# A change to a kernel

A Trainium2 kernel in raw Bass. Each change is traced through the code before it is run; then its result is given, and at the end why.

## The inputs

From the reference program:

~~~python
kernel_name = 'mk_cond_seq_d2_seqx_r8_b1f871'
~~~

The reference program's inputs, by name, type and shape:

~~~text
x: float32 [2, 512, 128]
cond_1024: float32 [2, 128]
L0_cond_norm1_w: float32 [128]
L0_cond_film1_w: float32 [128, 256]
L0_cond_film1_b: float32 [256]
L0_cond_q_w: float32 [128, 128]
L0_cond_q_b: float32 [128]
L0_cond_k_w: float32 [128, 128]
L0_cond_k_b: float32 [128]
L0_cond_v_w: float32 [128, 128]
L0_cond_v_b: float32 [128]
L0_cond_proj_w: float32 [128, 128]
L0_cond_proj_b: float32 [128]
L0_cond_norm2_w: float32 [128]
L0_cond_film2_w: float32 [128, 256]
L0_cond_film2_b: float32 [256]
L0_cond_mlp_w1: float32 [128, 512]
L0_cond_mlp_b1: float32 [512]
L0_cond_mlp_w2: float32 [512, 128]
L0_cond_mlp_b2: float32 [128]
L1_cond_W_ada: float32 [128, 128]
L1_cond_b_ada: float32 [128]
L1_cond_ln1_g: float32 [128]
L1_cond_ln1_b: float32 [128]
L1_cond_Wqkv: float32 [3072, 128]
L1_cond_qn_g: float32 [64]
L1_cond_qn_b: float32 [64]
L1_cond_kn_g: float32 [64]
L1_cond_kn_b: float32 [64]
L1_cond_Wout: float32 [128, 1024]
L1_cond_mlp_g: float32 [128]
L1_cond_mlp_b: float32 [128]
L1_cond_Wgate: float32 [8, 128]
L1_cond_fc1s: float32 [8, 512, 128]
L1_cond_b1s: float32 [8, 512]
L1_cond_fc2s: float32 [8, 128, 512]
L1_cond_b2s: float32 [8, 128]
~~~

## The kernel

This version passes the check below. Parts that the changes do not touch are left out, as marked.

~~~python
from contextlib import ExitStack
import concourse.bass as bass
from concourse import mybir
P = 128
F32 = mybir.dt.float32
F32R = mybir.dt.float32r
BF16 = mybir.dt.bfloat16
I32 = mybir.dt.int32
ALU = mybir.AluOpType
ACT = mybir.ActivationFunctionType
AX = mybir.AxisListType.X
BYTES = {F32: 4, F32R: 4, BF16: 2, I32: 4}
# ... lines 13 to 25 left out
def film_attention_then_expert_choice(
# ... lines 27 to 30 left out
    B, N, D = x.shape
    TOK = B * N
    TC = TOK // P
    NC = N // P
    HD = qn_g.shape[0]
# ... lines 36 to 40 left out
    E, DD, _ = fc1s.shape
    CAP = TOK // E
    DC = DD // P
    UNITS = H * B
# ... lines 45 to 52 left out
    assert D == P and CAP == P and B == 2 and NC == 4 and HD == 64 and HC == DC == 4 and E == 8
    ctx = ExitStack()
    with ctx:
        class Area:
            def __init__(self, start):
                self.at = start
            def __call__(self, name, shape, dt=F32):
                size = BYTES[dt]
                for n in shape[1:]:
                    size *= n
                t = nc.alloc_sbuf_tensor_at(name, shape, dt, offset=self.at)
                self.at += (size + 31) // 32 * 32
                return t
        def sem(name):
            return ctx.enter_context(nc.semaphore(name))
        pair0 = ctx.enter_context(nc.psum_tensor("pair0", [P, 2, 512], F32))
        bank = [pair0[:, 0, :], pair0[:, 1, :]]
        bank += [ctx.enter_context(nc.psum_tensor(f"bank{i}", [P, 512], F32)) for i in range(2, 6)]
        pair = ctx.enter_context(nc.psum_tensor("pair", [P, 2, 512], F32))
        bank += [pair[:, 0, :], pair[:, 1, :]]
        keep = Area((nc.sbuf_base + 31) // 32 * 32)
        ident = keep("ident", [P, P])
# ... lines 75 to 81 left out
        affine = keep("affine", [P, 3, 2, B])
        silu = keep("silu", [P, 3, B])
        x_att = keep("x_att", [P, TC, D])
# ... lines 85 to 91 left out
        area_start = keep.at
        early = Area(area_start)
        x_in = early("x_in", [P, TC, D])
        h_T = early("h_T", [P, TOK])
        h_hi = early("h_hi", [P, TOK], F32R)
        h_lo = early("h_lo", [P, TOK], F32R)
# ... lines 98 to 101 left out
        qT0 = early("qT0", [P, TOK])
        kT0 = early("kT0", [P, TOK])
        v0 = early("v0", [P, TC, D])
        oT0 = early("oT0", [P, TOK])
        u0 = Area(mlp_start)("u0", [P, HC, TOK])
        x_mid = early("x_mid", [P, TC, D])
        p0 = early("p0", [P, 2, N])
# ... lines 109 to 127 left out
        experts = Area(fc_start)
# ... lines 129 to 131 left out
        fc2_T = experts("fc2_T", [P, E, DC, D])
        b2_all = experts("b2_all", [P, E, D])
        loop = Area(max(early.at, experts.at))
        wqkv_raw = Area(loop.at)("wqkv_raw", [P, WC, D])
# ... lines 136 to 139 left out
        qk_sq = loop("qk_sq", [P, NC, 2, HD])
        qk_ss = loop("qk_ss", [P, NC, 2])
        qk_ms = loop("qk_ms", [P, NC, 2])
        qk_rstd = loop("qk_rstd", [P, NC, 2])
        qk_n = loop("qk_n", [P, 2, NC, 2, HD])
        v_new = loop("v_new", [P, 2, NC, D])
        v_s = loop("v_s", [P, PER, NC, D])
        kq32 = loop("kq32", [P, 2, N // 2])
        q_s = loop("q_s", [P, 2, 2, N], F32R)
        k_s = loop("k_s", [P, 2, 2, N], F32R)
        k_low = loop("k_low", [P, 2, 2, N], F32R)
        negmax = loop("negmax", [P, 4])
        probs = loop("probs", [P, 2, N])
        probs_T = loop("probs_T", [P, 2, NC, P])
        row_sum = loop("row_sum", [P, 2, NC])
        o_rec = loop("o_rec", [P, NC])
        moe = Area(loop2_start)
        moe2 = Area(w_start)
        onehot = moe("onehot", [P, TC, E, CAP], F32R)
        onehot_T = moe("onehot_T", [P, E, TOK], F32R)
        tn = moe2("tn", [P, TC, D])
        tn_hi = moe2("tn_hi", [P, TC, D], F32R)
# ... lines 162 to 172 stand in the diff
        gate_x = moe("gate_x", [P, TC, E])
        gate_m = moe("gate_m", [P, 2, TC])
        gate_r = moe("gate_r", [P, TC, E, 2], F32R)
        at_least = moe("at_least", [P, TC, CANDS, E], BF16)
        above = moe("above", [P, TC, E], BF16)
        ties = moe("ties", [P, TC, E], BF16)
        taken = moe("taken", [P, TC, E], BF16)
        rank = moe("rank", [P, TC, E])
        slot_of = moe("slot_of", [P, TC, E])
        need = moe("need", [P, E])
        thr = moe("thr", [P, E], I32)
        digit = moe("digit", [P, E], I32)
        cand = moe("cand", [P, CANDS, E], I32)
        next_offset = moe("next_offset", [P, CANDS, E], I32)
        hit = moe("hit", [P, CANDS, E])
        next_base = moe("next_base", [P, CANDS, E], I32)
        offset = moe("offset", [P, 2, CANDS, E])
        w_rows = Area(area_start + 20 * E * D)("w_rows", [E, 2, N])
        w_slot = moe("w_slot", [P, E])
        early_in, late_in, film1_in, film2_in, wada_in, x_loaded, qkv_in, bcast_in, mlp_in, wqkv_in, wout_in, fc_in = (
            sem(n) for n in ("early_in", "late_in", "film1_in", "film2_in", "wada_in", "x_loaded", "qkv_in", "bcast_in", "mlp_in",
                             "wqkv_in", "wout_in", "fc_in"))
        proj_in = sem("proj_in")
        consts = sem("consts")
        act_step, dve_step, pool_step = sem("act_step"), sem("dve_step"), sem("pool_step")
        cols_T, cols_ready, cond_exp, silu_ready, film1_done, ada_done, affine_ready = (
            sem(n) for n in ("cols_T", "cols_ready", "cond_exp", "silu_ready", "film1_done",
                             "ada_done", "affine_ready"))
        norm_in, norm_sq, norm_ss, norm_rstd, norm_done, norm_T, h_act, h_dve, h_split = (
            sem(n) for n in ("norm_in", "norm_sq", "norm_ss", "norm_rstd", "norm_done", "norm_T",
                             "h_act", "h_dve", "h_split"))
        xpb_ready, xmb_ready = sem("xpb_ready"), sem("xmb_ready")
        qkv0_done, q0_ready, k0_ready, v0_ready = (
            sem(n) for n in ("qkv0_done", "q0_ready", "k0_ready", "v0_ready"))
        s0_done, max0_done, exp0_done, p0_ready, pT0_done, pT0_copied, o0_done, o0_copied, proj0_done, mid_ready = (
            sem(n) for n in ("s0_done", "max0_done", "exp0_done", "p0_ready", "pT0_done", "pT0_copied",
                             "o0_done", "o0_copied", "proj0_done", "mid_ready"))
        u0_done, gelu0_done, y0_done = sem("u0_done"), sem("gelu0_done"), sem("y0_done")
        wT_done, wT_copied, w_summed, w_centred, w_split = (
            sem(n) for n in ("wT_done", "wT_copied", "w_summed", "w_centred", "w_split"))
        qkv_done, sq_done, ss_done, rstd_done, normed, v_taken, v_placed = (
            sem(n) for n in ("qkv_done", "sq_done", "ss_done", "rstd_done", "normed", "v_taken", "v_placed"))
        kqT_done, kq_affine, highs_done, lows_done, q_hi_moved, split_done, o_normed = (
            sem(n) for n in ("kqT_done", "kq_affine", "highs_done", "lows_done", "q_hi_moved", "split_done",
                             "o_normed"))
        o_rec_done = sem("o_rec_done")
        sq_summed = sem("sq_summed")
        scores_done, max_done, exp_done, probsT_done, probs_copied, pv_done = (
            sem(n) for n in ("scores_done", "max_done", "exp_done", "probsT_done", "probs_copied", "pv_done"))
        xaT_done, xaT_act, xaT_dve, logits_done, logits_sub, gate_exp, gate_ready = (
            sem(n) for n in ("xaT_done", "xaT_act", "xaT_dve", "logits_done", "logits_sub", "gate_exp",
                             "gate_ready"))
        tn_means, tn_centred, tn_ss, tn_split = (
            sem(n) for n in ("tn_means", "tn_centred", "tn_ss", "tn_split"))
        digit_step, cmp_done, count_done = sem("digit_step"), sem("cmp_done"), sem("count_done")
        masks_ready, ranks_done, taken_ready, slots_done, slots_ready, hot_dve, hot_pool, gate_split = (
            sem(n) for n in ("masks_ready", "ranks_done", "taken_ready", "slots_done", "slots_ready",
                             "hot_dve", "hot_pool", "gate_split"))
        fcT_done, fcT_copied = sem("fcT_done"), sem("fcT_copied")
        xg_done, xg_ready, wslot_done, wslot_ready, hotT_done, hotT_copied = (
# ... lines 233 to 239 stand in the diff
        def in_banks(p):
            two = pair0 if isinstance(p, int) and p == 1 else pair
            return two[:, :, :].rearrange("p a (c w) -> p (a c) w", c=2)
        def piece_at(t, p_in, lo=0, hi=P):
            half = p_in % 2 * (N // 2)
            return t[lo:hi, p_in // 2 % 2, :, half:half + N // 2]
        def group_unused(p, p_in):
            return 4 * (p - 2) if p_in % 2 == 0 else 4 * (p - 3)
        def attended(b):
            return UNITS - (B - 1 - b) * PER // B
        POOL_HEADS = H * 3 // 4
        QK_BANKS, WOUT_BANKS, V_BANKS = 2 * KC // 4, KC // 4, H // 4
        W_BANKS = QK_BANKS + WOUT_BANKS + V_BANKS
        def col(name, i=0):
            return cols[:, ROWS[name][0] + i:ROWS[name][0] + i + 1]
        as_row = lambda v: v.rearrange("(a d) -> a d", d=P)
        late_at = lambda name: ROWS[name][0] - EARLY
        early_loads = [(early_rows[ROWS[name][0]:ROWS[name][0] + ROWS[name][1], :], src) for name, src in (
            ("cond", cond), ("norm1_w", as_row(norm1_w)), ("film1_b", as_row(film1_b)), ("q_b", as_row(q_b)),
            ("k_b", as_row(k_b)))]
        late_loads = [(late_rows[late_at(name):late_at(name) + ROWS[name][1], :], src) for name, src in (
            ("norm2_w", as_row(norm2_w)), ("film2_b", as_row(film2_b)),
# ... lines 262 to 264 left out
        for name, halves in (("kq_g", (kn_g, qn_g)), ("kq_b", (kn_b, qn_b))):
            r = late_at(name)
            for half, v in enumerate(halves):
                late_loads.append((late_rows[r:r + 1, half * HD:half * HD + HD], v.rearrange("(a d) -> a d", a=1)))
        block = ctx.enter_context(nc.Block())
        @block.sync
        def _(sp):
            for dst, src in early_loads:
                sp.dma_start(dst, src).then_inc(early_in, 16)
            sp.dma_start(film1[:, :], film1_w).then_inc(film1_in, 16)
            for t, src in ((wq0, q_w), (wk0, k_w), (wv0, v_w)):
                sp.dma_start(t[:, :], src).then_inc(qkv_in, 16)
            for t, src in ((vb0, v_b), (pb0, proj_b), (mb0, mlp_b2)):
                sp.dma_start(t[:, :], src.rearrange("(a d) -> a d", a=1).to_broadcast([P, D]))\
                  .then_inc(bcast_in, 16)
            sp.dma_start(wada[:, :], W_ada).then_inc(wada_in, 16)
            for dst, src in late_loads:
                sp.dma_start(dst, src).then_inc(late_in, 16)
            sp.dma_start(film2[:, :], film2_w).then_inc(film2_in, 16)
            sp.dma_start(wp0[:, :], proj_w).then_inc(proj_in, 16)
            sp.dma_start(w10[:, :], mlp_w1).then_inc(mlp_in, 16)
            sp.dma_start(w20[:, :, :], mlp_w2.rearrange("(c p) d -> p c d", p=P)).then_inc(mlp_in, 16)
            sp.dma_start(wout[:, :], Wout).then_inc(wout_in, 16)
            sp.dma_start(wgate[:, :], Wgate).then_inc(wout_in, 16)
            sp.wait_ge(qkv_done, 1)
            sp.wait_ge(h_split, 2)
            sp.wait_ge(w_split, 3)
            sp.dma_start(fc1_raw[:, :, :, :], fc1s.rearrange("e (c p) d -> p e c d", p=P)).then_inc(fc_in, 16)
# ... lines 293 to 299 stand in the diff
        @block.gpsimd
        def _(pool):
            steps = [0]
            def link(ins):
                steps[0] += 1
                ins.then_inc(pool_step, 1)
                pool.wait_ge(pool_step, steps[0])
            link(pool.memset(ident[:, :], 0.0))
            pool.affine_select(out=ident[:, :], in_=ident[:, :], compare_op=ALU.not_equal, fill=1.0, base=0,
                               pattern=[[-1, P]], channel_multiplier=1).then_inc(consts, 1)
            pool.memset(minus_half[:, :], -0.5).then_inc(consts, 1)
            link(pool.memset(ones_bf[:, :], 1.0))
            pool.affine_select(out=before_bf[:, :], in_=ones_bf[:, :], compare_op=ALU.is_gt, fill=0.0, base=0,
                               pattern=[[1, P]], channel_multiplier=-1).then_inc(consts, 1)
            pool.iota(iota_row[:, :], [[1, P]], base=0, channel_multiplier=0,
                      allow_small_or_imprecise_dtypes=True).then_inc(consts, 1)
            pool.wait_ge(consts, 4)
            link(pool.memset(k_low[HD:P, :, :, :].bitcast(F32), 0.0))
            pool.wait_ge(consts, 2)
            def norm_scale(k, b, eps):
                pool.wait_ge(norm_ss, 2 * k + b + 1)
                at = slice(b * NC, b * NC + NC)
                link(pool.tensor_scalar(meansq[:, at], sumsq[:, at], 1.0 / D, eps, ALU.mult, ALU.add))
# ... lines 323 to 329 left out
            pool.tensor_tensor(x_in[:, :, :], x_in[:, :, :], bias(pb0), ALU.add).then_inc(xpb_ready, 1)
# ... lines 331 to 333 left out
            pool.tensor_tensor(x_mid[:, :, :], x_mid[:, :, :], bias(mb0), ALU.add).then_inc(xmb_ready, 1)
            pool.wait_ge(w_summed, 1)
            for t in range(2):
                at = slice(t * HD, t * HD + HD)
                last = pool.tensor_tensor(w_all[:, :, at], w_all[:, :, at],
                                          spread(wmean[:, :, t], [P, H, HD]), ALU.add)
            last.then_inc(w_centred, 1)
            pool.wait_ge(w_centred, 2)
            def weights_low(lo, hi):
                pool.tensor_tensor(w_lo[:, lo:hi, :], w_all[:, lo:hi, :], w_hi[:, lo:hi, :].bitcast(F32),
                                   ALU.subtract).then_inc(w_split, 1)
# ... lines 345 to 355 left out
            def piece_low(p, p_in, scales_before):
# ... lines 357 to 359 left out
                for lo, dst in ((HD, q_s), (0, k_low)):
                    hi = lo + HD
                    pool.tensor_tensor(piece_at(dst, p_in, lo, hi), kq32[lo:hi, :, :],
                                       piece_at(k_s, p_in, lo, hi).bitcast(F32), ALU.subtract)\
# ... lines 364 to 380 left out
            for b in range(B):
                at = slice(b * NC, b * NC + NC)
                pool.wait_ge(tn_means, NC * (b + 1))
                pool.tensor_tensor(tn[:, at, :], x_att[:, at, :], spread(centre[:, at], [P, NC, D]), ALU.add)\
                    .then_inc(tn_centred, 1)
            pool.wait_ge(tn_ss, TC)
            link(pool.tensor_scalar(meansq[:, :], sumsq[:, :], 1.0 / D, EPS1, ALU.mult, ALU.add))
            link(pool.tensor_tensor(rstd[:, :], meansq[:, :], minus_half[:, :], ALU.pow))
            link(pool.tensor_tensor(tn[:, :, :], tn[:, :, :], spread(rstd[:, :], [P, TC, D]), ALU.mult))
            link(pool.tensor_copy(tn_hi[:, :, :], tn[:, :, :]))
            pool.tensor_tensor(tn_lo[:, :, :], tn[:, :, :], tn_hi[:, :, :].bitcast(F32), ALU.subtract)\
# ... lines 392 to 399 left out
        def _(act):
# ... lines 401 to 409 left out
            act.activation(silu[:, 0, :], cols[:, 0:B], ACT.Exp, scale=-1.0).then_inc(cond_exp, 1)
            def into_h(k):
# ... lines 412 to 414 left out
                act.activation(h_T[:, 0:N], bank[1][:, :], ACT.Identity, bias=affine[:, k, 1, 0:1],
                               scale=affine[:, k, 0, 0:1]).then_inc(h_act, 1)
            into_h(0)
            for b in range(B):
                act.wait_ge(qkv0_done, 3 * b + 2)
                act.activation(kT0[:, b * N:b * N + N], bank[5 + b][:, :], ACT.Identity, bias=col("k_b"))\
                   .then_inc(k0_ready, 1)
            def turned0(g):
                act.wait_ge(pT0_done, g + 1)
                wait(act, o0_done, g - 1)
                act.activation(pT0[:, g % 2, :, :].rearrange("p c n -> p (c n)"), bank[3 + g % 2][:, :],
                               ACT.Copy).then_inc(pT0_copied, 1)
# ... lines 427 to 435 left out
            for b in range(B):
                act.wait_ge(mid_ready, b + 1)
                square(x_mid, b)
            def copy_weights(n):
                act.wait_ge(wT_done, n + 1)
                src = bank[5 + n % 3]
                if n < QK_BANKS:
                    t, h0 = (1, 0)[n * 4 // KC], n * 8 % H
                    act.activation(w_all[:, h0:h0 + 8, t * HD:t * HD + HD],
                                   src[:, :].rearrange("p (h d) -> p h d", d=HD), ACT.Copy)\
                       .then_inc(wT_copied, 1)
                elif n < QK_BANKS + WOUT_BANKS:
                    m = n - QK_BANKS
                    act.activation(wout_T[:, 4 * m:4 * m + 4, :].rearrange("p c d -> p (c d)"), src[:, :],
                                   ACT.Copy).then_inc(wT_copied, 1)
                else:
# ... lines 452 to 454 left out
                    act.activation(heads[:, m % 2, :, :],
                                   src[:, :].rearrange("p (h d) -> p h d", d=D), ACT.Copy)\
# ... lines 457 to 460 left out
            for n in range(B * HC):
                b, c = n // HC, n % HC
                act.wait_ge(u0_done, n + 1)
                act.activation(u0[:, c, b * N:b * N + N], bank[3 + n % 2][:, :], ACT.Gelu,
# ... lines 465 to 467 left out
                if n == V_BANKS:
                    act.wait_ge(wT_done, W_BANKS + 1)
                    act.activation(wgate_T[:, :], bank[6][:, 0:E], ACT.Copy).then_inc(wT_copied, 1)
# ... lines 471 to 477 left out
            def piece_in(p, p_in):
# ... lines 479 to 484 left out
                act.activation(v_new[:, p_in % 2, :, :], qkv[:, :, 2 * HD:2 * HD + D], ACT.Copy)\
                   .then_inc(v_taken, 1)
            def piece_place(p, p_in):
# ... lines 488 to 490 left out
                act.activation(v_s[:, heads:heads + 2, chunks:chunks + 2, :],
                               v_new[:, p_in % 2, :, :].rearrange("p (c h) d -> p h c d", h=2), ACT.Copy)\
# ... lines 493 to 505 left out
            def copy_probs(g, c):
                wait(act, probsT_done, g + 1)
                wait(act, pv_done, g - 1)
                act.activation(probs_T[:, c % 2, :, :].rearrange("p c n -> p (c n)"), bank[2 + c % 2][:, :],
                               ACT.Copy).then_inc(probs_copied, 1)
# ... lines 511 to 537 left out
            for b in range(B):
                act.wait_ge(o_normed, attended(b))
                for t in range(b * NC, b * NC + NC):
                    act.activation(tn_sq[:, t, :], x_att[:, t, :], ACT.Identity, scale=-1.0 / D,
                                   accum_out=centre[:, t:t + 1]).then_inc(tn_means, 1)
                if b == 0:
                    act.wait_ge(xaT_done, 1)
                    act.activation(xa_T[:, 0:N], bank[6], ACT.Copy).then_inc(xaT_act, 1)
# ... lines 546 to 551 left out
                act.activation(tn_sq[:, t, :], tn[:, t, :], ACT.Square, accum_out=sumsq[:, t:t + 1])\
                   .then_inc(tn_ss, 1)
            for n in range(2 * E):
                act.wait_ge(fcT_done, n + 1)
                dst = fc1_T[:, n, :] if n < E else fc2_T[:, n - E, :, :].rearrange("p c d -> p (c d)")
                act.activation(dst, bank[1 + n % 4][:, :], ACT.Copy).then_inc(fcT_copied, 1)
            for c in range(TC):
                if c == TC - 1:
                    for q in range(2):
                        act.wait_ge(xg_done, q + 1)
                        act.activation(xg[:, 4 * q:4 * q + 4, :].rearrange("p e n -> p (e n)"),
                                       bank[1 + q][:, :], ACT.Identity, bias=col("mlp_b"),
                                       scale=col("mlp_g")).then_inc(xg_ready, 1)
                for q in range(2):
                    act.wait_ge(hotT_done, 2 * c + q + 1)
                    act.activation(onehot_T[:, 4 * q:4 * q + 4, c * P:c * P + P],
                                   bank[5 + q][:, :].rearrange("p (e n) -> p e n", e=4), ACT.Copy)\
                       .then_inc(hotT_copied, 1)
            for e in range(E):
                act.wait_ge(fc1_done, e + 1)
                wait(act, fc2_done, e - 1)
                for c in range(DC):
# ... lines 574 to 581 stand in the diff
            def link(ins):
                steps[0] += 1
                ins.then_inc(dve_step, 1)
                dve.wait_ge(dve_step, steps[0])
            def sum_squares(k, b):
                dve.wait_ge(norm_sq, 2 * k + b + 1)
                at = slice(b * NC, b * NC + NC)
                dve.tensor_reduce(sumsq[:, at], sq0[:, at, :], AX, ALU.add).then_inc(norm_ss, 1)
            def scaled(k, b, src):
                dve.wait_ge(norm_rstd, 2 * k + b + 1)
                at = slice(b * NC, b * NC + NC)
                dve.tensor_tensor(xn[:, at, :], src[:, at, :], spread(rstd[:, at], [P, NC, D]), ALU.mult)\
                   .then_inc(norm_done, 1)
            def into_h(k):
                dve.wait_ge(norm_T, 2 * k + 2)
                dve.tensor_scalar(h_T[:, N:TOK], bank[2][:, :], affine[:, k, 0, 1:2], affine[:, k, 1, 1:2],
                                  ALU.mult, ALU.add).then_inc(h_dve, 1)
            sum_squares(0, 0)
            sum_squares(0, 1)
            dve.wait_ge(cols_T, 1)
            dve.tensor_copy(cols[:, 0:EARLY], bank[0][:, 0:EARLY]).then_inc(cols_ready, 1)
            dve.wait_ge(cond_exp, 1)
            link(dve.tensor_scalar(silu[:, 0, :], silu[:, 0, :], 1.0, None, ALU.add))
            link(dve.reciprocal(silu[:, 1, :], silu[:, 0, :]))
            dve.tensor_tensor(silu[:, 2, :], silu[:, 1, :], cols[:, 0:B], ALU.mult).then_inc(silu_ready, 1)
            scaled(0, 0, x_in)
            def film_affine(k, film, fb, w):
                link(dve.tensor_scalar(affine[:, k, 0, :], film[:, 0:B], col(fb), 1.0, ALU.add, ALU.add))
                dve.tensor_scalar(affine[:, k, 0, :], affine[:, k, 0, :], col(w), None, ALU.mult)
                link(dve.tensor_scalar(affine[:, k, 1, :], film[:, B:2 * B], col(fb, 1), None, ALU.add))
# ... lines 612 to 615 left out
            def late_cols():
                dve.wait_ge(cols_T, 2)
                link(dve.tensor_copy(cols[:, EARLY:NROWS], bank[0][:, 0:NROWS - EARLY]))
                r = ROWS["kq_g"][0]
                dve.tensor_scalar(cols[HD:P, r:r + 2], cols[HD:P, r:r + 2], float(HD) ** -0.5, None, ALU.mult)
                dve.tensor_copy(wada_T[:, :], bank[0][:, P:2 * P]).then_inc(cols_ready, 1)
            def late_affine():
                dve.wait_ge(ada_done, 1)
                film_affine(1, bank[0], "film2_b", "norm2_w")
                for b in range(B):
                    dve.tensor_copy(affine[:, 2, 0, b:b + 1], col("ln1_g"))
                link(dve.tensor_scalar(affine[:, 2, 1, :], bank[0][:, 8:8 + B], col("b_ada"), col("ln1_b"),
                                       ALU.add, ALU.add))
# ... lines 629 to 631 left out
            for b in range(B):
                dve.wait_ge(qkv0_done, 3 * b + 1)
                dve.tensor_scalar(qT0[:, b * N:b * N + N], bank[3 + b][:, :], col("q_b"), float(D) ** -0.5,
                                  ALU.add, ALU.mult).then_inc(q0_ready, 1)
                dve.wait_ge(qkv0_done, 3 * b + 3)
                dve.tensor_tensor(v0[:, b * NC:b * NC + NC, :],
                                  bank[(7, 0)[b]][:, :].rearrange("p (c d) -> p c d", d=D),
                                  vb0[:, :].unsqueeze(1).to_broadcast([P, NC, D]), ALU.add).then_inc(v0_ready, 1)
            def attended0(b):
                dve.wait_ge(o0_done, NC * (b + 1))
                dve.tensor_copy(oT0[:, b * N:b * N + N], bank[5 + b][:, :]).then_inc(o0_copied, 1)
            def batch_out0(b):
                dve.wait_ge(proj0_done, b + 1)
                dve.wait_ge(xpb_ready, 1)
                dve.tensor_tensor(x_mid[:, b * NC:b * NC + NC, :], x_in[:, b * NC:b * NC + NC, :],
                                  bank[(7, 0)[b]][:, :].rearrange("p (c d) -> p c d", d=D), ALU.add)\
                   .then_inc(mid_ready, 1)
            for g in range(TC + 1):
# ... lines 650 to 653 left out
                if g:
                    k = g - 1
                    dve.wait_ge(exp0_done, k + 1)
                    link(dve.reciprocal(soft0[:, k, 2:3], soft0[:, k, 1:2]))
                    dve.tensor_scalar(p0[:, k % 2, :], p0[:, k % 2, :], soft0[:, k, 2:3], None, ALU.mult)\
# ... lines 659 to 675 left out
            link(dve.tensor_reduce(wmean[:, :, :],
                                   w_all[:, :, 0:2 * HD].rearrange("p h (t d) -> p h t d", d=HD), AX, ALU.add, negate=True))
            dve.tensor_scalar(wmean[:, :, :], wmean[:, :, :], 1.0 / HD, None, ALU.mult).then_inc(w_summed, 1)
# ... lines 679 to 681 left out
            def block_out(b):
                at = slice(b * NC, b * NC + NC)
                dve.wait_ge(y0_done, b + 1)
                dve.wait_ge(xmb_ready, 1)
                link(dve.tensor_tensor(x_att[:, at, :], x_mid[:, at, :],
                                       bank[(7, 0)[b]][:, :].rearrange("p (c d) -> p c d", d=D), ALU.add))
                link(dve.tensor_reduce(centre[:, at], x_att[:, at, :], AX, ALU.add, negate=True))
                link(dve.tensor_scalar(centre[:, at], centre[:, at], 1.0 / D, None, ALU.mult))
                dve.tensor_tensor(xn[:, at, :], x_att[:, at, :], spread(centre[:, at], [P, NC, D]), ALU.add)\
                   .then_inc(norm_in, 1)
            def split_h(b):
                at = slice(b * N, b * N + N)
                dve.wait_ge((h_act, h_dve)[b], 3)
                link(dve.tensor_copy(h_hi[:, at], h_T[:, at]))
                dve.tensor_tensor(h_lo[:, at], h_T[:, at], h_hi[:, at].bitcast(F32), ALU.subtract)\
# ... lines 697 to 699 left out
            rest = slice(POOL_HEADS, H)
            dve.wait_ge(w_centred, 2)
            dve.tensor_tensor(w_lo[:, rest, :], w_all[:, rest, :], w_hi[:, rest, :].bitcast(F32),
                              ALU.subtract).then_inc(w_split, 1)
# ... lines 704 to 707 left out
            def piece_ss(p):
                wait(dve, sq_done, p + 1)
                dve.tensor_reduce(qk_ss[:, :, :], qk_sq[:, :, :, :], AX, ALU.add).then_inc(sq_summed, 1)
                wait(dve, sq_summed, p + 1)
                wait(dve, rstd_done, p)
                dve.tensor_scalar(qk_ms[:, :, :], qk_ss[:, :, :], 1.0 / HD, EPS1, ALU.mult, ALU.add)\
                   .then_inc(ss_done, 1)
            def piece_norm(p, p_in):
# ... lines 716 to 718 left out
                dve.tensor_tensor(qk_n[:, p_in % 2, :, :, :],
                                  in_banks(p)[:, :, 0:2 * HD].rearrange("p c (t d) -> p c t d", d=HD),
                                  spread(qk_rstd[:, :, :], [P, NC, 2, HD]), ALU.mult).then_inc(normed, 1)
# ... lines 722 to 737 left out
            def unit_out(u, slot, b):
# ... lines 739 to 743 left out
                for c in range(NC):
                    at = x_att[:, b * NC + c, :]
                    last = dve.scalar_tensor_tensor(out=at, in0=o[:, c, :], scalar=o_rec[:, c:c + 1], in1=at,
                                                    op0=ALU.mult, op1=ALU.add)
# ... lines 748 to 781 left out
            unit_out(UNITS - 1, 1, B - 1)
# ... lines 783 to 789 left out
            dve.tensor_copy(xa_T[:, N:TOK], bank[6]).then_inc(xaT_dve, 1)
            logits = bank[7][:, 0:TC * E].rearrange("p (c e) -> p c e", e=E)
            dve.wait_ge(logits_done, 1)
            link(dve.tensor_reduce(gate_m[:, 0, :], logits, AX, ALU.max))
            dve.tensor_tensor(gate_x[:, :, :], logits, spread(gate_m[:, 0, :], [P, TC, E]), ALU.subtract)\
               .then_inc(logits_sub, 1)
            dve.wait_ge(gate_exp, 1)
            link(dve.tensor_reduce(gate_m[:, 0, :], gate_x[:, :, :], AX, ALU.add))
            link(dve.reciprocal(gate_m[:, 1, :], gate_m[:, 0, :]))
            link(dve.tensor_tensor(gate[:, :, :], gate_x[:, :, :], spread(gate_m[:, 1, :], [P, TC, E]), ALU.mult))
# ... lines 800 to 802 left out
            def settle(n, slot):
                done = INITS + OPS * n
                dve.wait_ge(digit_step, done - 1)
                for half in range(2):
                    at = slice(half * NC, half * NC + NC)
# ... lines 808 to 811 left out
                dve.tensor_scalar(next_offset[:, :, :], offset[:, slot, :, :], 1.0 / (1 << DIGIT), None,
                                  ALU.mult).then_inc(digit_step, 1)
                dve.tensor_scalar(offset[:, 1 - slot, :, :], offset[:, slot, :, :], 1.0 / (1 << DIGIT), None,
                                  ALU.mult).then_inc(digit_step, 1)
# ... lines 816 to 820 left out
                dve.scalar_tensor_tensor(out=hit[:, :, :], in0=counts, scalar=CAP - 0.5,
                                         in1=offset[:, slot, 0:1, :].to_broadcast([P, CANDS, E]),
                                         op0=ALU.is_ge, op1=ALU.mult).then_inc(digit_step, 1)
                dve.wait_ge(digit_step, done + 4)
                with nc.allow_low_precision(reason="whole numbers, at most 7 times a power of two"):
                    dve.tensor_reduce(digit[:, :], hit[:, :, :].rearrange("p c e -> p e c"), AX, ALU.add)\
# ... lines 827 to 840 left out
            link(dve.tensor_copy(gate_r[:, :, :, 0], gate[:, :, :]))
            dve.tensor_tensor(gate_r[:, :, :, 1], gate[:, :, :], gate_r[:, :, :, 0].bitcast(F32), ALU.subtract)\
               .then_inc(gate_split, 1)
            dve.wait_ge(ranks_done, 1)
            link(dve.tensor_scalar(need[:, :], bank[0][:, 0:E], -1.0, float(CAP), ALU.mult, ALU.add))
            ranks = bank[0][:, 64:64 + TC * E].rearrange("p (c e) -> p c e", e=E)
            link(dve.tensor_tensor(rank[:, :, :], ranks, over(need[:, :]), ALU.is_lt))
            link(dve.tensor_tensor(rank[:, :, :], rank[:, :, :], ties[:, :, :], ALU.mult))
            dve.tensor_tensor(taken[:, :, :], rank[:, :, :], above[:, :, :], ALU.add).then_inc(taken_ready, 1)
            dve.wait_ge(taken_ready, 1)
            dve.wait_ge(slots_done, 1)
            slots = bank[0][:, 128:128 + TC * E].rearrange("p (c e) -> p c e", e=E)
            link(dve.scalar_tensor_tensor(out=slot_of[:, :, :].rearrange("p c e -> p (c e)"),
                                          in0=bank[0][:, 128:128 + TC * E], scalar=-NOWHERE,
                                          in1=taken[:, :, :].rearrange("p c e -> p (c e)"),
                                          op0=ALU.add, op1=ALU.mult))
            dve.tensor_scalar(slot_of[:, :, :], slot_of[:, :, :], NOWHERE, None, ALU.add).then_inc(slots_ready, 1)
            dve.wait_ge(slots_ready, 1)
            for c in range(TC // 4 * 3):
                for e in range(E):
                    last = dve.tensor_scalar(onehot[:, c, e, :], iota_row[:, :], slot_of[:, c, e:e + 1], None,
                                             ALU.is_equal)
# ... lines 863 to 874 stand in the diff
            for e in range(E):
# ... lines 876 to 895 stand in the diff
            def turn4(dst, srcs):
                for n, s in enumerate(srcs):
                    last = pe.transpose(dst[:, n * P:n * P + P], s, ident[:, :])
                return last
            pe.wait_ge(consts, 1)
            pe.wait_ge(early_in, 16 * len(early_loads))
            pe.transpose(bank[0][:, 0:EARLY], early_rows[:, :], ident[0:EARLY, 0:EARLY]).then_inc(cols_T, 1)
            pe.wait_ge(cols_ready, 1)
            pe.wait_ge(film1_in, 16)
            def film_products(dst, w):
                for part in range(2):
                    last = pe.matmul(dst[:, B * part:B * part + B], w[:, part * D:part * D + D],
                                     cols[:, 0:B], start=True, stop=True)
                return last
            film_products(bank[4], film1).then_inc(film1_done, 1)
            def late_turns():
                pe.wait_ge(late_in, 16 * len(late_loads))
                pe.wait_ge(wada_in, 16)
                pe.wait_ge(v0_ready, 2)
                pe.transpose(bank[0][:, 0:NROWS - EARLY], late_rows[:, :],
                             ident[0:NROWS - EARLY, 0:NROWS - EARLY])
                pe.transpose(bank[0][:, P:2 * P], wada[:, :], ident[:, :]).then_inc(cols_T, 1)
            def late_products():
# ... lines 919 to 922 left out
                pe.matmul(bank[0][:, 8:8 + B], wada_T[:, :], silu[:, 2, :], start=True, stop=True)\
                  .then_inc(ada_done, 1)
            def turn_norm(k, b):
                pe.wait_ge(norm_done, 2 * k + b + 1)
                turn4(bank[1 + b], [xn[:, b * NC + c, :] for c in range(NC)]).then_inc(norm_T, 1)
# ... lines 928 to 932 left out
            for b in range(B):
                hb = h_T[:, b * N:b * N + N]
# ... lines 935 to 943 left out
            def scores0(g):
# ... lines 945 to 948 left out
                pe.matmul(bank[1 + g % 2][:, :], qT0[:, g * P:g * P + P], kT0[:, b * N:b * N + N],
                          start=True, stop=True).then_inc(s0_done, 1)
            def turn0(g):
# ... lines 952 to 955 left out
                turn4(bank[3 + g % 2], [p0[:, g % 2, c * P:c * P + P] for c in range(NC)]).then_inc(pT0_done, 1)
# ... lines 957 to 991 left out
            def make_weights(n):
                wait(pe, wT_copied, n - 2)
                dst = bank[5 + n % 3]
                if n < QK_BANKS:
                    last = turn4(dst, [wqkv_raw[:, 4 * n + c, :] for c in range(4)])
                elif n < QK_BANKS + WOUT_BANKS:
                    at = (n - QK_BANKS) * 4
                    last = turn4(dst, [wout[:, (at + c) * P:(at + c + 1) * P] for c in range(4)])
                else:
                    if n == QK_BANKS + WOUT_BANKS:
                        pe.wait_ge(wT_copied, QK_BANKS + WOUT_BANKS)
                    for k in range(4):
                        m = n - QK_BANKS - WOUT_BANKS
                        h = m // 2 * 8 + 2 * k + m % 2
                        part = slice(h % 2 * HD, h % 2 * HD + HD)
                        last = pe.matmul(dst[:, k * D:k * D + D], wqkv_raw[part, 2 * KC + h // 2, :],
                                         wout_T[part, h // 2, :], start=True, stop=True)
# ... lines 1009 to 1015 left out
            def up0(n):
# ... lines 1017 to 1020 left out
                pe.matmul(bank[3 + n % 2][:, :], w10[:, c * P:c * P + P], h_T[:, b * N:b * N + N],
# ... lines 1022 to 1037 left out
            pe.transpose(bank[6][:, 0:E], wgate[:, :], ident[0:E, 0:E]).then_inc(wT_done, 1)
# ... lines 1039 to 1046 left out
            def project(p, p_in, head):
# ... lines 1048 to 1050 left out
                for c in range(2):
                    at = (p_in // 2 % 2 * NC + p_in % 2 * 2 + c) * P
                    for n, (h_part, w_part) in enumerate(((h_hi, w_hi), (h_hi, w_lo), (h_lo, w_hi))):
# ... lines 1054 to 1057 left out
            def turn_piece(p, p_in):
                wait(pe, normed, p + 1)
                wait(pe, kq_affine, p)
                turn4(bank[5], [qk_n[:, p_in % 2, 2 * c + h, :, :].rearrange("p t d -> p (t d)")
                                for h in range(2) for c in range(2)]).then_inc(kqT_done, 1)
            def scores(g, u, c, j):
# ... lines 1064 to 1066 left out
                at, slot, h = slice(c * P, c * P + P), j // 2, j % 2
# ... lines 1068 to 1070 left out
            def turn_probs(g, c):
                wait(pe, exp_done, g + 1)
                wait(pe, probs_copied, g - 1)
                turn4(bank[2 + c % 2], [probs[:, c % 2, k * P:k * P + P] for k in range(NC)])\
# ... lines 1075 to 1117 left out
            def turn_tokens(b):
# ... lines 1119 to 1121 left out
                turn4(bank[6], [x_att[:, b * NC + c, :] for c in range(NC)]).then_inc(xaT_done, 1)
# ... lines 1123 to 1133 left out
            def turn_experts(n):
# ... lines 1135 to 1137 left out
                turn4(bank[1 + n % 4], src).then_inc(fcT_done, 1)
# ... lines 1139 to 1150 left out
            def before(at, mask, done):
                flat = lambda lo, hi: bank[0][:, at + lo * E:at + hi * E]
                pe.matmul(flat(0, TC), before_bf[:, :], mask[:, :, :].rearrange("p c e -> p (c e)"),
                          start=True, stop=False, skip_group_check=True)
                for c in range(TC - 1):
                    last = pe.matmul(flat(c + 1, TC).rearrange("p (c e) -> p c e", e=E), ones_bf[:, :],
                                     mask[:, c, :].unsqueeze(1).to_broadcast([P, TC - 1 - c, E]),
                                     start=False, stop=(c == TC - 2), skip_group_check=True)
# ... lines 1159 to 1163 left out
            pe.wait_ge(taken_ready, 1)
            before(128, taken, slots_done)
            pe.wait_ge(tn_split, 1)
            pe.wait_ge(fcT_copied, 2 * E)
            for c in range(TC):
                if c < TC // 4 * 3:
                    pe.wait_ge(hot_dve, c + 1)
                else:
                    pe.wait_ge(hot_pool, c + 1 - TC // 4 * 3)
                for q in range(2):
                    for n, part in enumerate((tn_hi, tn_lo)):
                        last = pe.matmul(bank[1 + q][:, :], part[:, c, :],
                                         onehot[:, c, 4 * q:4 * q + 4, :].rearrange("p e n -> p (e n)"),
                                         start=(c == 0 and n == 0), stop=(c == TC - 1 and n == 1))
                    if c == TC - 1:
                        last.then_inc(xg_done, 1)
                for q in range(2):
                    if c:
                        pe.wait_ge(hotT_copied, 2 * c - 1 + q)
                    turn4(bank[5 + q], [onehot[:, c, 4 * q + e, :].bitcast(F32) for e in range(4)])\
                        .then_inc(hotT_done, 1)
            pe.wait_ge(gate_split, 1)
# ... lines 1186 to 1192 stand in the diff
                if c == TC - 1:
                    last.then_inc(w_rows_done, 1)
            def turn_weights(q):
# ... lines 1196 to 1202 stand in the diff
                    pe.wait_ge(xg_ready, 2)
                wait(pe, gelu_done, e - 1)
                for c in range(DC):
                    last = pe.matmul(bank[1 + e % 2][:, c * CAP:c * CAP + CAP], fc1_T[:, e, c * P:c * P + P],
                                     xg[:, e, :], start=True, stop=True)
                last.then_inc(fc1_done, 1)
            def down(e):
# ... lines 1210 to 1227 stand in the diff
            slot_weights(0, range(TC // 2, TC))
            for e in range(E):
                if e + 1 < E:
                    up(e + 1)
                down(e)
                if e == 0:
                    turn_weights(0)
                if e == 1:
                    pe.wait_ge(hotT_copied, 2 * TC)
                    slot_weights(1, range(TC))
                if e == 3:
                    turn_weights(1)
# ... lines 1240 to 1249 stand in the diff
        'W_ada', 'b_ada', 'ln1_g', 'ln1_b', 'Wqkv', 'qn_g', 'qn_b', 'kn_g', 'kn_b', 'Wout', 'mlp_g', 'mlp_b',
        'Wgate', 'fc1s', 'b1s', 'fc2s', 'b2s')]
def kernel(**inputs):
    import numpy as np
    import concourse.bacc as bacc
    from concourse.bass_utils import run_bass_kernel_spmd
    nc = bacc.Bacc("TRN2", target_bir_lowering=False, num_devices=1)
    arrays, args = {}, []
    for name in _INS:
        a = np.ascontiguousarray(inputs[name])
        arrays[f"in_{name}_dram"] = a
        args.append(nc.dram_tensor(f"in_{name}_dram", a.shape, mybir.dt.from_np(a.dtype),
                                   kind="ExternalInput").ap())
    args.append(nc.dram_tensor("out_dram", inputs["x"].shape, F32, kind="ExternalOutput").ap())
    film_attention_then_expert_choice(nc, *args)
    r = run_bass_kernel_spmd(nc, [arrays], core_ids=[0])
    return r.results[0]["out_dram"]
~~~

## The check

Each version is built for the chip and then run in the instruction-level simulator with its race detector on. The run must end, and the outputs must be finite and agree with the reference within bounds. A version can fail by a data race, a semaphore race, a deadlock, NaN or inf, wrong values, a read of memory that it has not written, or a refusal by the build. The simulator fills memory that was never written with NaN and refuses most reads of bytes that still belong to an earlier tile.

## Change 1, to the kernel above

~~~diff
--- before.py
+++ after.py
@@ -162,11 +162,9 @@
         tn_lo = moe2("tn_lo", [P, TC, D], F32R)
         xa_T = moe2("xa_T", [P, TOK])
         tn_sq = moe2("tn_sq", [P, TC, D])
-        y_hi = Area(area_start)("y_hi", [P, E, D], F32R)
-        y_lo = Area(area_start + 4 * E * D)("y_lo", [P, E, D], F32R)
+        y_parts = Area(area_start)("y_parts", [P, E, 2, D], F32R)
         y_sum = Area(area_start + 8 * E * D)("y_sum", [P, 2, D])
         final = Area(area_start + 12 * E * D)("final", [P, TC, D])
-        sum_T = Area(area_start + 16 * E * D)("sum_T", [P, TOK])
         xg = moe("xg", [P, E, CAP])
         ug = moe("ug", [P, 2, DC, CAP])
         gate = moe("gate", [P, TC, E])
@@ -233,7 +231,7 @@
             sem(n) for n in ("xg_done", "xg_ready", "wslot_done", "wslot_ready", "hotT_done",
                              "hotT_copied"))
         w_rows_done, w_rows_copied = sem("w_rows_done"), sem("w_rows_copied")
-        sum_copied, sumT_done = sem("sum_copied"), sem("sumT_done")
+        high_added = sem("high_added")
         fc1_done, gelu_done, fc2_done, y_ready, sum_done, final_ready, stored = (
             sem(n) for n in ("fc1_done", "gelu_done", "fc2_done", "y_ready", "sum_done", "final_ready",
                              "stored"))
@@ -293,7 +291,7 @@
             sp.dma_start(fc2_raw[:, :, :], fc2s.rearrange("e d h -> d e h")).then_inc(fc_in, 16)
             sp.dma_start(b2_all[:, :, :], b2s.unsqueeze(0).to_broadcast([P, E, D])).then_inc(fc_in, 16)
             for half in range(2):
-                sp.wait_ge(final_ready, half + 1)
+                sp.wait_ge(final_ready, NC // 2 * (half + 1))
                 sp.dma_start(out[half].rearrange("(c p) d -> p c d", p=P),
                              final[:, half * NC:half * NC + NC, :]).then_inc(stored, 16)
             sp.wait_ge(stored, 32)
@@ -574,8 +572,6 @@
                     last = act.activation(ug[:, e % 2, c, :], bank[1 + e % 2][:, c * CAP:c * CAP + CAP],
                                           ACT.Gelu_apprx_tanh, bias=col("b1s", e * DC + c))
                 last.then_inc(gelu_done, 1)
-            act.wait_ge(sum_done, 1)
-            act.activation(sum_T[:, 0:N], bank[7], ACT.Copy).then_inc(sum_copied, 1)
         @block.vector
         def _(dve):
             steps = [0]
@@ -863,12 +859,12 @@
                 last.then_inc(hot_dve, 1)
             def copy_weights(q):
                 dve.wait_ge(w_rows_done, q + 1)
-                dve.tensor_copy(w_rows[:, q, :], bank[7 - q][0:E, :]).then_inc(w_rows_copied, 1)
+                dve.tensor_copy(w_rows[:, q, :], bank[(7, 0)[q]][0:E, :]).then_inc(w_rows_copied, 1)
             def join_weights(q):
                 at = 256 + E * E // 2 * q
                 dve.wait_ge(wslot_done, q + 1)
                 dve.tensor_reduce(w_slot[:, E // 2 * q:E // 2 * (q + 1)],
-                                  bank[0][:, at:at + E // 2 * (E + 2)].rearrange("p (e k) -> p e k", k=E + 2)[:, :, 0:2],
+                                  bank[3][:, at:at + E // 2 * (E + 2)].rearrange("p (e k) -> p e k", k=E + 2)[:, :, 0:2],
                                   AX, ALU.add).then_inc(wslot_ready, 1)
                 dve.wait_ge(wslot_ready, q + 1)
             copy_weights(0)
@@ -876,20 +872,21 @@
                 if e % (E // 2) == 0:
                     join_weights(e // (E // 2))
                 dve.wait_ge(fc2_done, e + 1)
-                link(dve.tensor_tensor(y_sum[:, e % 2, :], b2_all[:, e, :], bank[3 + e % 2][:, 0:D], ALU.add))
-                link(dve.tensor_scalar(y_hi[:, e, :], y_sum[:, e % 2, :], w_slot[:, e:e + 1], None, ALU.mult))
-                dve.scalar_tensor_tensor(out=y_lo[:, e, :], in0=y_sum[:, e % 2, :], scalar=w_slot[:, e:e + 1],
-                                         in1=y_hi[:, e, :].bitcast(F32), op0=ALU.mult, op1=ALU.subtract)\
+                link(dve.tensor_tensor(y_sum[:, e % 2, :], b2_all[:, e, :], bank[3][:, e % 2 * D:e % 2 * D + D], ALU.add))
+                link(dve.tensor_scalar(y_parts[:, e, 0, :], y_sum[:, e % 2, :], w_slot[:, e:e + 1], None, ALU.mult))
+                dve.scalar_tensor_tensor(out=y_parts[:, e, 1, :], in0=y_sum[:, e % 2, :], scalar=w_slot[:, e:e + 1],
+                                         in1=y_parts[:, e, 0, :].bitcast(F32), op0=ALU.mult, op1=ALU.subtract)\
                    .then_inc(y_ready, 1)
                 if e == 1:
                     copy_weights(1)
-            dve.wait_ge(sum_done, 2)
-            dve.wait_ge(sum_copied, 1)
-            dve.tensor_copy(sum_T[:, N:TOK], bank[5][:, :]).then_inc(sum_copied, 1)
-            for half in range(2):
-                dve.wait_ge(sumT_done, half + 1)
-                dve.tensor_tensor(final[:, half * NC:half * NC + NC, :], x_att[:, half * NC:half * NC + NC, :],
-                                  bank[1 + half][:, :].rearrange("p (c d) -> p c d", d=D), ALU.add)\
+            for n in range(TC // 2):
+                two = slice(2 * n, 2 * n + 2)
+                sums = bank[4 + n][:, :].rearrange("p (c k d) -> p c k d", k=2, d=D)
+                dve.wait_ge(sum_done, n + 1)
+                dve.tensor_tensor(final[:, two, :], x_att[:, two, :], sums[:, :, 0, :], ALU.add)\
+                   .then_inc(high_added, 1)
+                dve.wait_ge(high_added, n + 1)
+                dve.tensor_tensor(final[:, two, :], final[:, two, :], sums[:, :, 1, :], ALU.add)\
                    .then_inc(final_ready, 1)
         @block.tensor
         def _(pe):
@@ -1186,7 +1183,7 @@
             pe.wait_ge(slots_ready, 1)
             def slot_weights(q, chunks):
                 for c in chunks:
-                    last = pe.matmul(bank[7 - q][0:E, :],
+                    last = pe.matmul(bank[(7, 0)[q]][0:E, :],
                                      gate_r[:, c, 4 * q:4 * q + 4, :].rearrange("p e n -> p (e n)"),
                                      onehot[:, c, 4 * q:4 * q + 4, :].rearrange("p e n -> p (e n)"),
                                      start=(c == 0), stop=(c == TC - 1))
@@ -1196,7 +1193,7 @@
                 pe.wait_ge(w_rows_copied, q + 1)
                 for e in range(E // 2):
                     at = 256 + E * (E // 2 * q + e)
-                    last = pe.transpose(bank[0][:, at:at + E], w_rows[:, q, e * CAP:e * CAP + CAP], ident[0:E, 0:E])
+                    last = pe.transpose(bank[3][:, at:at + E], w_rows[:, q, e * CAP:e * CAP + CAP], ident[0:E, 0:E])
                 last.then_inc(wslot_done, 1)
             def up(e):
                 if e < 2:
@@ -1210,18 +1207,19 @@
                 pe.wait_ge(gelu_done, e + 1)
                 wait(pe, y_ready, e - 1)
                 for c in range(DC):
-                    last = pe.matmul(bank[3 + e % 2][:, 0:D], ug[:, e % 2, c, :], fc2_T[:, e, c, :],
+                    last = pe.matmul(bank[3][:, e % 2 * D:e % 2 * D + D], ug[:, e % 2, c, :], fc2_T[:, e, c, :],
                                      start=(c == 0), stop=(c == DC - 1))
                 last.then_inc(fc2_done, 1)
             def scatter(e):
                 if e == 0:
                     pe.wait_ge(hotT_copied, 2 * TC)
                 pe.wait_ge(y_ready, e + 1)
-                for b, dst in enumerate((bank[7], bank[5])):
-                    for n, part in enumerate((y_hi, y_lo)):
-                        last = pe.matmul(dst[:, :], part[:, e, :], onehot_T[:, e, b * N:b * N + N],
-                                         start=(e == 0 and n == 0), stop=(e == E - 1 and n == 1))
-                    if e == E - 1:
+                for t in range(TC):
+                    last = pe.matmul(bank[4 + t // 2][:, t % 2 * 2 * D:(t % 2 + 1) * 2 * D],
+                                     onehot_T[:, e, t * P:t * P + P],
+                                     y_parts[:, e, :, :].rearrange("p k d -> p (k d)"),
+                                     start=(e == 0), stop=(e == E - 1), skip_group_check=True)
+                    if e == E - 1 and t % 2:
                         last.then_inc(sum_done, 1)
             slot_weights(0, range(TC // 2))
             up(0)
@@ -1240,10 +1238,6 @@
                 if e:
                     scatter(e - 1)
             scatter(E - 1)
-            for b in range(B):
-                pe.wait_ge(sum_copied, b + 1)
-                turn4(bank[1 + b], [sum_T[:, (b * NC + c) * P:(b * NC + c + 1) * P] for c in range(NC)])\
-                    .then_inc(sumT_done, 1)
 _INS = ['x', 'cond_1024'] + ['L0_cond_' + n for n in (
     'norm1_w', 'film1_w', 'film1_b', 'q_w', 'q_b', 'k_w', 'k_b', 'v_w', 'v_b', 'proj_w', 'proj_b', 'norm2_w',
     'film2_w', 'film2_b', 'mlp_w1', 'mlp_b1', 'mlp_w2', 'mlp_b2')] + ['L1_cond_' + n for n in (
~~~

### Trace

1. Hunks in order.
 - `y_hi`, `y_lo` become `y_parts` [P,E,2,D]. `sum_T` is removed.
 - Semaphores `sum_copied`, `sumT_done` go and `high_added` comes.
 - SP waits `final_ready` for `NC // 2 * (half + 1)`, that is 2 and 4.
 - ACT loses its `sum_T` copy from bank 7.
 - DVE `copy_weights` reads bank 7 for q=0 and bank 0 for q=1. `join_weights` reads bank 3 from column 256.
 - The DVE expert loop reads bank 3, column half `e % 2`, and writes `y_parts`.
 - The DVE tail adds from banks 4 to 7 into `final` in two steps.
 - PE `slot_weights` writes bank 7 or 0, `turn_weights` writes bank 3, and `down` writes bank 3 halves.
 - `scatter` now has one matmul per token chunk into banks 4 to 7. The final PE transposes are removed.

2. Bytes of `y_parts`. 8·2·128·4 = 8192 bytes = 8·E·D. The old pair filled the same span (4·E·D each), and `y_sum` still starts at `area_start + 8 * E * D`. Slice `y_parts[:, e, :, :]` is 256 contiguous values, so `rearrange("p k d -> p (k d)")` is sound. Part 0 is written by the linked `tensor_scalar` and part 1 by `scalar_tensor_tensor`, which increments `y_ready`. PE reads after `pe.wait_ge(y_ready, e + 1)`. No byte is read unwritten.

3. Matmul operands in `scatter`. Stationary is `onehot_T[:, e, t*P:t*P+P]`, slots × tokens. Moving is [slots, 256]. The output is 128 tokens × 256 columns, 1 KiB, so two chunks fill one 2 KiB bank: t=0 in bank 4 columns 0:256, t=1 in columns 256:512, up to t=6,7 in bank 7. Both operands are F32R, and the orientation gives tokens on partitions, as `final` needs. The transposes are rightly unnecessary.

4. Are banks 4 to 7 free at `scatter(0)`? Bank 4 last held fc transposes, closed by `pe.wait_ge(fcT_copied, 2 * E)`. Banks 5 and 6 held the one-hot transposes, closed by `pe.wait_ge(hotT_copied, 2 * TC)`. Bank 7 held `w_rows` for q=0. `turn_weights(0)` waits `w_rows_copied` 1 at e=0, before `scatter(0)` at e=1. All four are free.

5. Bank 0 for q=1. `slot_weights(1, ...)` runs at e==1. The last printed DVE read of bank 0 is `slot_of`, linked before `slots_ready`, and PE has `pe.wait_ge(slots_ready, 1)`. The move also keeps this bank away from the scatter sums. Closed.

6. Bank 3 contents. `down(e)` uses columns 0:128 or 128:256. The weight transposes land at 256 + 8·(4q+e), columns 256:320. `down(1)` with `start=True` clears status bits of the bank but not data, so the turned weights stay readable. Only one `down` group is open at a time, because its four matmuls are contiguous on PE. Reuse of a half at e waits `y_ready` e-1: expert e-2 has been read. The bytes are safe.

7. Is the bank itself safe? While DVE reads expert e-1 from one half of bank 3, `down(e)` waits only `gelu_done` e+1 and `y_ready` e-1, so PE may write the other half. For e=1 the y_ready threshold is 0. The Trainium skill's PSUM page says that two engines on one bank and quadrant at once collide even at disjoint columns. Nothing orders this pair, where the old `bank[3 + e % 2]` separated it. In a typical trip PE runs `scatter(e-1)` and `up(e+2)` between `down(e)` and `down(e+1)`, while DVE reads just after `down(e)`, so actual overlap depends on timing. This is a real hazard. Whether it is reported depends on whether bank sharing or only byte overlap is examined.

8. Status bits in the scatter sums, by hand in bank 4. The flags are `start=(e == 0)` for every t.
 - e=0, t=0: start clears the bank's bits, writes columns 0:256 and sets their bits.
 - e=0, t=1: start again clears the bits of the whole bank, writes 256:512 and sets only those bits. Columns 0:256 keep expert 0's data with bits clear.
 - e=1, t=0: `start=False` finds clear bits and overwrites. Expert 0's product is lost and the bits are set.
 - e=1, t=1: bits set, adds to expert 0. Correct.
 - e=2 to 7: both halves add.
 The PSUM page of the Trainium skill describes this case: two open groups in one bank cannot both carry the first-matmul flag. Can another line save it? No memset of banks 4 to 7 is added, and `skip_group_check=True` only silences a check. `before` avoids the trap by giving `start=True` once over the entire column range. Here the same loss occurs in banks 5, 6 and 7.

9. Size of the effect. Chunks t = 0, 2, 4, 6 lose expert 0's contribution, high and low parts alike. Expert 0 has CAP = 128 chosen tokens out of 1024, spread over eight chunks, so many lie in even chunks. Their rows in `final` lack a whole gated expert output, finite but far beyond rounding.

10. Removed waits. ACT's `sum_done` wait and the `sum_copied`/`sumT_done` waits leave with their transfers. The new tail has `sum_done` rising after t=1,3,5,7 of e=7, and DVE waits 1,2,3,4. Bank 4 is then read while PE writes bank 5 onward, so no sharing arises.

11. Tail arithmetic. `sums` is [P,2,2,128]. Each add takes one PSUM input. The in-place second add waits `high_added` n+1, which closes the same-engine read after write. `final_ready` reaches 4; SP waits 2 and 4, matching chunks 0:4 and 4:8. No deadlock shows: `turn_weights(1)` at e=3 needs `w_rows_copied` 2, which DVE gives after expert 1.

12. Weighing. The bit clearing of step 8 happens on every schedule and corrupts even chunks. The bank 3 sharing of step 7 is the rival; if same-bank access without an order is flagged, it would be met earlier as a race. Its bytes are disjoint and its overlap depends on timing, so the certain fault ranks first. The forecast is finite but wrong outputs.

Verdict before the run: it gives wrong values (chance of passing: 3 in 100).

### Result

The version failed with a data race.

~~~text
PsumBankConflict: PSUM bank conflict (core 0): PE WRITE(bank3) and the earlier DVE READ(bank3) both use PSUM bank 3, partitions 0-31, and nothing orders them: the earlier instruction is DVE instruction #732 and engine PE is only synchronized with DVE instructions through #731.
Prior Instruction I-2004 : DVE TensorReduce wait:S[wslot_done]>=1 out=[dt.float32@w_slot_154_set:[[8, 128], [1, 4]]] in=[dt.float32@bank3_set+256:[[512, 128], [10, 4], [1, 2]]] op=AluOpType.add axis=AxisListType.X  update:S[wslot_ready]++1
Current Instruction I-3723 :  PE Matmult wait:S[gelu_done]>=2 out=[dt.float32@bank3_set+128:[[512, 128], [1, 128]]] in=[dt.float32@fc2_T_102_set+512:[[4096, 128], [1, 128]], dt.float32@ug_134_set+512:[[1024, 128], [1, 128]]] start_tensor_calc=True stop_tensor_calc=False tile_size=(128, 128) tile_position=(0, 0) 
~~~

## Trying a fix

Step 7's missing order: `down(1)` (I-3723) writes `bank3` while PE knows DVE only through #731, not `join_weights(0)`'s reduce #732 (I-2004). Expert reads and `join_weights(1)` need ordering against bank 3's next write too. Step 8's clearing by `start` also needs mending, as it corrupts sums silently.

~~~diff
--- before.py
+++ after.py
@@ -1192,4 +1192,6 @@
             def turn_weights(q):
                 pe.wait_ge(w_rows_copied, q + 1)
+                if q:
+                    pe.wait_ge(y_ready, E // 2)
                 for e in range(E // 2):
                     at = 256 + E * (E // 2 * q + e)
@@ -1206,5 +1208,7 @@
             def down(e):
                 pe.wait_ge(gelu_done, e + 1)
-                wait(pe, y_ready, e - 1)
+                wait(pe, y_ready, e)
+                if e == E // 2:
+                    pe.wait_ge(wslot_ready, 2)
                 for c in range(DC):
                     last = pe.matmul(bank[3][:, e % 2 * D:e % 2 * D + D], ug[:, e % 2, c, :], fc2_T[:, e, c, :],
@@ -1219,5 +1223,5 @@
                                      onehot_T[:, e, t * P:t * P + P],
                                      y_parts[:, e, :, :].rearrange("p k d -> p (k d)"),
-                                     start=(e == 0), stop=(e == E - 1), skip_group_check=True)
+                                     start=(e == 0 and t % 2 == 0), stop=(e == E - 1), skip_group_check=True)
                     if e == E - 1 and t % 2:
                         last.then_inc(sum_done, 1)
~~~

`y_ready` at e puts `down(e)` after the earlier expert's reads and, for e=1, after `join_weights(0)`. `turn_weights(1)` waits for expert 3's read, and `down(4)` for `join_weights(1)`. Each awaited count needs only PE work issued earlier, so no deadlock should arise. One `start` per sum bank lets the odd chunk overwrite on clear bits and both accumulate afterwards. The left-out helper `wait` and the precision of the new sums are the remaining risks. Chance of passing: 90 in 100.

The patched version passed the check.

The run confirms that no reported bank 3 conflict, wrong value or deadlock remains; no hunk was tested alone, and the patched version was not run on a chip. The patch cures the fault with more order than needed: `y_ready` also awaits two DVE operations that do not touch bank 3. It gives up the overlap of `down(e)` with expert e-1's DVE work, so the two column halves no longer allow that overlap.

## Why change 1 failed

The rule is the Trainium skill's: on its PSUM page two engines must be kept apart by bank × quadrant, whichever columns they use. Before the change, `join_weights` read bank 0 and `down` alternated banks 3 and 4, so the `y_ready` threshold e-1 was enough for each bank's reuse.

A run on a chip can go wrong too: the skill says that an overlapping read and write raise `PSUM_COLLISION` and that the read mostly returns wrong data. No run shows whether these two would overlap in time.

The trace in hindsight. Step 6 was the first place to miss the fault, though what it says of the bytes and the status bits holds. It placed the turned weights and `down(1)` in one bank and asked only whether the data survived: "The bytes are safe." It never asked what orders `join_weights(0)` before `down(1)`.

Step 7 asked the right question, and had the threshold 0, but applied it only to the DVE read of the expert sums. That pair is also unordered, yet the message names the reduce, which DVE issues before it.

Step 12 then ranked the race below wrong values because "its overlap depends on timing". The stated check runs a race detector, and a missing order needs no actual overlap. The race is also met at `down(1)`, before any `scatter` result can be compared.

Step 8's fault, `start=(e == 0)` on both halves of a bank, follows from the skill's zero-region rule, but its effect was never run alone. The patched version does not have it: `start=(e == 0 and t % 2 == 0)` clears each bank once.

To carry over. When a change packs several small PSUM results into one bank, list every read and write that another engine makes in the same bank and 32-partition quadrant, at any column, and find the wait that orders each such pair. Treat a missing order as a certain detector failure, even where real overlap depends on timing.
